# A change to a kernel

A Trainium2 kernel in raw Bass. Each change is traced through the code before it is run; then its result is given, and at the end why.

## The inputs

From the reference program:

~~~python
kernel_name = 'mk_perceiver_d1_seqx_r4_dd0b7d'
~~~

The reference program's inputs, by name, type and shape:

~~~text
x: float32 [16, 64, 256]
ctx_1024: float32 [16, 1601, 256]
L0_xattn_Wq: float32 [256, 512]
L0_xattn_Wk: float32 [256, 512]
L0_xattn_Wv: float32 [256, 512]
L0_xattn_Wo: float32 [512, 256]
L0_xattn_bo: float32 [256]
L0_attn_Wq: float32 [256, 256]
L0_attn_bq: float32 [256]
L0_attn_Wk: float32 [256, 256]
L0_attn_bk: float32 [256]
L0_attn_Wv: float32 [256, 256]
L0_attn_bv: float32 [256]
L0_attn_Wo: float32 [256, 256]
L0_attn_bo: float32 [256]
L0_ffn_w_gate: float32 [1024, 256]
L0_ffn_w_up: float32 [1024, 256]
L0_ffn_w_down: float32 [256, 1024]
~~~

## The kernel

This version passes the check below. Parts that the changes do not touch are left out, as marked.

~~~python
from contextlib import ExitStack
import concourse.bass as bass
from concourse import mybir
F32 = mybir.dt.float32
F32R = mybir.dt.float32r
BF16 = mybir.dt.bfloat16
ACT = mybir.ActivationFunctionType
ALU = mybir.AluOpType
AX = mybir.AxisListType
P = 128
BANK = 512
ROUND = 1.5 * 2.0 ** 23
MASKED = -1e30
def perceiver_layer(nc, a, out):
    NB, S, D = a["x"].shape
    M = a["ctx_nat"].shape[1]
    HID = a["xWq"].shape[1]
    DH = 64
    NH = HID // DH
    SCALE = DH ** -0.5
    KD = D // P
    NJ = NH // 2
# ... lines 23 to 30 left out
    ROWS = NB * S
    RT = ROWS // P
# ... lines 33 to 35 left out
    AH, AD = 16, D // 16
    HO = P // AD
    F = a["w_gate"].shape[1]
    FT = F // P
    QMAX, QEPS = 127.0, 1e-5
    assert (KD, len(CH), NG, NQ, RT) == (2, NC, 4, BANK, 8) and NC == 4 and NB % 2 == 0
    x_rows = a["x"].rearrange("b s d -> (b s) d").rearrange("(r p) d -> p r d", p=P)
    out_rows = out.rearrange("b s d -> (b s) d").rearrange("(r p) d -> p r d", p=P)
    with ExitStack() as ctx:
        def sb(name, shape, dt=F32):
# ... lines 46 to 52 stand in the diff
        ident = sb("ident", [P, P])
        ident16 = sb("ident16", [P, P], BF16)
        xs = sb("xs", [P, RT, D])
        heads = sb("heads", [P, NJ, ROWS])
        wk_hi = sb("wk_hi", [P, NJ, D], F32R)
        wk_lo = sb("wk_lo", [P, NJ, D], F32R)
# ... lines 59 to 71 left out
        prob = sb("prob", [P, 2, NJ, M])
# ... lines 73 to 77 left out
        rinv = sb("rinv", [P, 2, NJ])
        stats = sb("stats", [P, RT, 6])
# ... lines 80 to 87 left out
        xnT, wq = (prob1[:, at:at + KD * n].rearrange("p (k r) -> p k r", k=KD)
                   for at, n in ((RT * D, ROWS), (RT * D + KD * ROWS, HID)))
        PW = 2 * P
        up8 = sb("up8", [P, KD * F], BF16)
        w_q8 = [heads[:, :, 0:PW].bitcast(BF16), up8[:, :].rearrange("p (n c) -> p n c", n=NJ),
                heads[:, :, PW:2 * PW].bitcast(BF16)]
        bias_qkv = sb("bias_qkv", [P, 3, KD])
        bias_q = sb("bias_q", [P, KD])
# ... lines 96 to 101 stand in the diff
        w_mean = sb("w_mean", [P, 3])
        w_scale = sb("w_scale", [P, 3])
        hid_k = sb("hid_k", [P, 3])
        prob0 = prob[:, 0, :, :].rearrange("p j m -> p (j m)")
        w_raw = [prob0[:, n * KD * F:(n + 1) * KD * F] for n in range(3)]
        sq_raw = raw_t[:, :, :, :].rearrange("p a k n -> p a (k n)")
        ct_hi_f = ct_hi[:, :, :].rearrange("p k m -> p (k m)")
        ct_lo_f = ct_lo[:, :, :].rearrange("p k m -> p (k m)")
        def parts_at(m, n):
            return tuple(f[:, m:m + n * D].rearrange("p (k d) -> p k d", k=n) for f in (ct_hi_f, ct_lo_f))
# ... lines 112 to 124 stand in the diff
        xn_f = both[:, :, at:at + D]
        relu = both[:, :, at:at + F]
# ... lines 127 to 134 stand in the diff
        def pair_parts(at, n, w):
            return tuple(f[:, at:at + n * w].rearrange("p (k r) -> p k r", k=n) for f in (cn_hi_f, cn_lo_f))
        h_in = pair_parts(0, NJ, PW)
# ... lines 138 to 151 stand in the diff
        mv_p = sb("mv_p", [P, 2, 2, 2])
        var_p = sb("var_p", [P, 2, 2])
        rstd_p = sb("rstd_p", [P, 2, 2])
        spare = sb("spare", [P, 4])
        (amax, aclip, ainv, ascale, a2, c_h, hmax, hraw, habs, hinv, hscale, out_k) = (
            sb(name, [P, 2]) for name in ("amax", "aclip", "ainv", "ascale", "a2", "c_h", "hmax", "hraw", "habs", "hinv",
                                          "hscale", "out_k"))
        wkT = prob[:, 0, 1, 0:NJ * D].rearrange("p (k n) -> p k n", k=NJ)
# ... lines 160 to 198 left out
        ot_ok = sem("ot_ok")
        heads_ok = sem("heads_ok")
# ... lines 201 to 216 stand in the diff
        masks_ok = sem("masks_ok")
        causal_ok = sem("causal_ok")
# ... lines 219 to 223 left out
        wclip_ok = sem("wclip_ok")
        wround_ok = sem("wround_ok")
        wq8_ok = sem("wq8_ok")
        hidk_ok = sem("hidk_ok")
# ... lines 228 to 235 stand in the diff
        def starts(b):
            return isinstance(b, int) and b == 0
# ... lines 238 to 240 left out
        block = ctx.enter_context(nc.Block())
# ... lines 242 to 327 left out
        def _(pool):
# ... lines 329 to 366 left out
            for h in range(2):
                here = slice(h * RT // 2, (h + 1) * RT // 2)
# ... lines 369 to 386 left out
            pool.tensor_tensor(xs[:, :, :], xs[:, :, :], bo_bc.unsqueeze(1).broadcast_to([P, RT, D]),
                               ALU.add).then_inc(bo_ok, 1)
# ... lines 389 to 396 left out
            def split_square(n, slot_):
                pool.wait_ge(sq_hi_ok, n + 1)
                pool.tensor_tensor(ct_lo_f[:, n * 4 * D:(n + 1) * 4 * D], sq_raw[:, slot_, :],
                                   ct_hi_f[:, n * 4 * D:(n + 1) * 4 * D].bitcast(F32), ALU.subtract
                                   ).then_inc(sq_lo_ok, 1)
            split_square(0, 0)
            split_n(NB - 1, 1)
            split_square(1, 1)
# ... lines 405 to 414 stand in the diff
            def rstd_of(n, stage, p):
                pool.wait_ge(T["var" + stage], p + 1)
                pool.tensor_tensor(rstd_p[:, n, :], var_p[:, n, :], nhalf[:, 0:2], ALU.pow).then_inc(T["rstd" + stage], 1)
            def keep_x(p):
                pool.tensor_copy(xs[:, bass.ds(p * 2, 2), :], x_f).then_inc(T["kept"], 1)
            def add_bias(p):
                pool.wait_ge(T["xn1"], p * 2 + 2)
                if not starts(p):
                    pool.wait_ge(T["xn2"], p * 2)
# ... lines 424 to 433 stand in the diff
                add_bias(i + 1)
            rstd_of(1, "2", RT // 2 - 1)
            keep_x(RT // 2 - 1)
        @block.scalar
        def _(act):
            def split_t(b, c, scored):
# ... lines 440 to 443 left out
                act.activation(ct_hi[:, :, lo:hi], raw_t[:, c % 2, :, 0:hi - lo], ACT.Copy).then_inc(t_hi_ok, 1)
            def split_n(b, g, read):
# ... lines 446 to 450 left out
                act.activation(cn_hi[0:n, lo:hi, :], raw_n[0:n, g % 2, 0:hi - lo, :], ACT.Copy).then_inc(n_hi_ok, 1)
            def exps(b, par, j):
                act.wait_ge(nmax_ok, b * 3 + max(j, 1))
                act.activation(prob[:, par, j, :], prob[:, par, j, :], ACT.Exp, bias=nmax[:, par, j:j + 1],
                               scale=1.0, accum_out=rsum[:, par, j:j + 1]).then_inc(exp_ok, 1)
# ... lines 456 to 468 left out
            def heads_in(p):
                act.activation(h_in[0], heads[:, :, bass.ds(p * PW, PW)], ACT.Copy).then_inc(T["heads_hi"], 1)
# ... lines 471 to 543 left out
            def round_weights(n):
                act.wait_ge(wscale_ok, 1)
                act.activation(w_raw[n], w_raw[n], ACT.Copy, bias=ROUND, scale=w_scale[:, n:n + 1]).then_inc(wround_ok, 1)
            round_weights(0)
            split_acc(NB - 1, 1)
            round_weights(1)
# ... lines 550 to 590 stand in the diff
                    act.activation(hid[:, t, :], hid[:, t, :], ACT.Copy, bias=ROUND, scale=hscale[:, t:t + 1]
                                   ).then_inc(T["hround"], 1)
            def split_o(p):
                act.wait_ge(T["ot"], p + 1)
                for k in range(KD):
                    act.activation(oT[0][:, k, :], a_ps[1][:, k * PW:(k + 1) * PW], ACT.Identity,
                                   bias=bias_qkv[:, 2, k:k + 1], scale=1.0).then_inc(T["ot_hi"], 1)
# ... lines 598 to 610 stand in the diff
                    take_gate(pf)
                    square_gate(pf)
                if pa is not None:
                    exp_turn(pa)
                if pa is not None:
                    split_o(pa)
                if pf is not None:
# ... lines 618 to 625 left out
        def _(dve):
# ... lines 627 to 648 left out
            def place_q(pair, m):
# ... lines 650 to 652 left out
                for h in range(2):
                    rows = slice(h * DH, (h + 1) * DH)
                    q = heads[rows, tiles_, bass.ds(pair * 2 * S, 2 * S)].rearrange("p j (b q) -> p j b q", b=2)
                    here = slice(h * S, (h + 1) * S)
# ... lines 657 to 682 left out
            def heads_in(p):
                src = heads[:, :, bass.ds(p * PW, PW)]
                dve.wait_ge(T["heads_hi"], p + 1)
                dve.tensor_tensor(h_in[1], src, h_in[0].bitcast(F32), ALU.subtract).then_inc(T["heads_lo"], 1)
# ... lines 687 to 765 left out
            dve.wait_ge(q_out, 2 * NJ)
# ... lines 767 to 775 left out
            def weights_q(n):
                dve.wait_ge(wround_ok, n + 1)
                dve.tensor_scalar(w_q8[n], w_raw[n].rearrange("p (n c) -> p n c", n=NJ), ROUND - 1.0, ROUND, ALU.max, ALU.subtract).then_inc(wclip_ok, 1)
                dve.wait_ge(wclip_ok, n + 1)
                dve.tensor_scalar(w_q8[n], w_q8[n], 1.0, None, ALU.min).then_inc(wq8_ok, 1)
            def statistics(n, stage, p, x):
# ... lines 782 to 790 stand in the diff
            def normalise_rows(n, stage, p, x, xn_):
                dve.wait_ge(T["rstd" + stage], p + 1)
                for t in range(2):
                    dve.tensor_scalar(xn_[:, t, :], x[:, t, :], mv_p[:, n, t, 0:1], rstd_p[:, n, t:t + 1],
                                      ALU.subtract, ALU.mult).then_inc(T["xn" + stage], 1)
            def add_cross(p, banks=a_ps):
                if not starts(p):
                    dve.wait_ge(T["bias"], p)
                for t in range(2):
                    dve.wait_ge(T["y1"], p * 2 + (t + 1))
                    dve.tensor_tensor(x_a[:, t, :].unsqueeze(1), banks[2 * t][:, 0:D].unsqueeze(1),
                                      xs[:, bass.ds(p * 2 + t, 1), :], ALU.add).then_inc(T["x1"], 1)
            def split_x(p):
# ... lines 804 to 852 stand in the diff
                    dve.scalar_tensor_tensor(out=oT[1][:, k, :], in0=a_ps[1][:, k * PW:(k + 1) * PW],
                                             scalar=bias_qkv[:, 2, k:k + 1], in1=oT[0][:, k, :].bitcast(F32),
                                             op0=ALU.add, op1=ALU.subtract).then_inc(T["ot_lo"], 1)
            def add_attention(p):
                dve.wait_ge(T["bias"], p + 1)
                for t in range(2):
                    dve.wait_ge(T["y2"], p * 2 + (t + 1))
                    dve.tensor_tensor(x_f[:, t, :], a_ps[3 - 2 * t][:, 0:D], x_f[:, t, :], ALU.add).then_inc(T["x2"], 1)
# ... lines 861 to 867 stand in the diff
                    dve.wait_ge(T["xn2"], p * 2 + (t + 1))
                    dve.tensor_reduce(amax[:, t:t + 1], xn_f[:, t, :], AX.X, ALU.max, apply_absolute_value=True
# ... lines 870 to 873 left out
                dve.reciprocal(ainv[:, :], aclip[:, :]).then_inc(T["ainv"], 1)
                dve.wait_ge(T["ainv"], p + 1)
                dve.tensor_scalar(ascale[:, :], ainv[:, :], QMAX, None, ALU.mult).then_inc(T["ascale"], 1)
                dve.wait_ge(T["ascale"], p + 1)
# ... lines 878 to 886 stand in the diff
                dve.scalar_tensor_tensor(out=c_h[:, :], in0=a2[:, :], scalar=hid_k[:, 1:2], in1=aclip[:, :],
                                         op0=ALU.mult, op1=ALU.mult).then_inc(T["c"], 1)
            def hidden(p):
# ... lines 890 to 901 stand in the diff
                dve.wait_ge(T["hmax"], p * 2 + 2)
                dve.wait_ge(T["c"], p + 1)
                dve.tensor_tensor(hraw[:, :], hmax[:, :], c_h[:, :], ALU.mult).then_inc(T["hraw"], 1)
                dve.wait_ge(T["hraw"], p + 1)
                dve.tensor_scalar(habs[:, :], hraw[:, :], QEPS, None, ALU.max).then_inc(T["habs"], 1)
                dve.wait_ge(T["habs"], p + 1)
                dve.reciprocal(hinv[:, :], habs[:, :]).then_inc(T["hinv"], 1)
                dve.wait_ge(T["hinv"], p + 1)
# ... lines 910 to 919 stand in the diff
                for t in range(2):
                    dve.wait_ge(T["y3"], p * 2 + (t + 1))
                    dve.scalar_tensor_tensor(out=xs[:, bass.ds(p * 2 + t, 1), :], in0=f_ps[2 * t + 1][:, 0:D].unsqueeze(1),
                                             scalar=out_k[:, t:t + 1], in1=xs[:, bass.ds(p * 2 + t, 1), :],
                                             op0=ALU.mult, op1=ALU.add).then_inc(T["x3"], 1)
            def step(pa, pf):
# ... lines 926 to 940 stand in the diff
                if pf is None:
                    add_cross(pa + 1, f_ps)
                    statistics(0, "1", pa + 1, x_a)
                    normalise_rows(0, "1", pa + 1, x_a, xn_a)
                    dve.wait_ge(T["heads_lo"], 2)
                    weights_q(2)
                if pf is not None:
                    hidden(pf)
                if pa is not None:
                    take_outputs(pa)
                if pf is not None:
                    hidden_scales(pf)
# ... lines 953 to 959 stand in the diff
                        normalise_rows(0, "1", pa + 1, x_a, xn_a)
                if pf is None:
                    split_x(pa + 1)
                if pa is not None:
                    add_attention(pa)
                    statistics(1, "2", pa, x_f)
                    if pf is not None and not is_last(pa):
# ... lines 967 to 972 stand in the diff
            statistics(0, "1", 0, x_a)
            normalise_rows(0, "1", 0, x_a, xn_a)
# ... lines 975 to 977 left out
            dve.scalar_tensor_tensor(out=hid_k[:, 0:1], in0=w_mean[:, 0:1], scalar=QMAX ** -3, in1=w_mean[:, 0:1],
                                     op0=ALU.mult, op1=ALU.mult).then_inc(hidk_ok, 1)
            dve.wait_ge(hidk_ok, 1)
# ... lines 981 to 990 stand in the diff
                step(i + 1, i)
            step(RT // 2 - 1, RT // 2 - 2)
            step(None, RT // 2 - 1)
        @block.tensor
        def _(pe):
            def fold_q(pair, g):
                m, k = g // KD, g % KD
                if k == 0:
                    pe.wait_ge(qs_ok, pair * 4 + (2 * m + 2))
                if g >= 2:
                    pe.wait_ge(qp_lo_ok, pair * NG_Q + (g - 1))
                for j in (2 * m, 2 * m + 1):
                    for i, (w, q) in enumerate(((wk_hi, qs_hi), (wk_hi, qs_lo), (wk_lo, qs_hi))):
                        last = pe.matmul(pair_ps[g % 2][:, j % 2, :, :], w[:, j, k * P:(k + 1) * P], q[:, j, :, :],
                                         start=(j == 2 * m and i == 0), stop=(i == 2), skip_group_check=True)
                last.then_inc(qp_ok, 1)
            def scores(b, par, pair, n, first):
# ... lines 1008 to 1018 left out
                for i, (q, c_t) in enumerate(parts):
                    for k in range(KD):
                        last = pe.matmul(o, q[:, par, k, j * P:(j + 1) * P], c_t[:, k, lo:lo + w],
                                         start=(i == 0 and k == 0), stop=(i == 2 and k == KD - 1))
                last.then_inc(score_ok, 1)
            def turn(b, par, t):
# ... lines 1025 to 1027 left out
                for j in range(NJ):
                    last = pe.transpose(turn_ps[s][0:n, j * P:(j + 1) * P], prob[:, par, j, t * P:t * P + n],
                                        ident[:, :])
                last.then_inc(turn_ok, 1)
            def pv(b, par, t):
# ... lines 1033 to 1037 left out
                for k in range(KD):
                    parts = ((cn_hi, pt_hi), (cn_hi, pt_lo), (cn_lo, pt_hi))
                    for i, (c_n, p_t) in enumerate(parts):
                        last = pe.matmul(acc_ps[par][k][:, :], c_n[0:n, t, k * P:(k + 1) * P], p_t[0:n, s, :],
                                         start=(t == 0 and i == 0), stop=(t == NT - 1 and i == 2),
                                         skip_group_check=True)
                last.then_inc(pv_ok, 1)
            def head_outputs(pair):
                pe.wait_ge(acc_lo_ok, pair * 2 * KD + 2 * KD)
                for j in range(NJ):
                    for i, (w, s) in enumerate(((wv_hi, acc_hi), (wv_hi, acc_lo), (wv_lo, acc_hi))):
                        for k in range(KD):
                            last = pe.matmul(pair_ps[j // 2][:, j % 2, :, :], w[:, k, j * P:(j + 1) * P],
# ... lines 1051 to 1091 left out
            def project_q(h, js):
                pe.wait_ge(xt_out, (h + 1) * RT // 2)
                for j in js:
                    if h == 0 and j >= 2 or j == 3:
                        pe.wait_ge(q_out, h * NJ + (j - 1))
                    for k in range(KD):
                        last = pe.matmul(q_bank(h, j)[:, :], wq[:, k, j * P:(j + 1) * P],
# ... lines 1099 to 1124 left out
            def project(o, moving, weights, nk, cols_):
                mh, ml = moving
                wh, wl = weights
                for i, (m, w) in enumerate(((mh, wh), (mh, wl), (ml, wh))):
                    for k in range(nk):
                        last = pe.matmul(o, m[:, k, cols_], w[:, k, :], start=(i == 0 and k == 0),
# ... lines 1131 to 1138 left out
            def turn_x(p):
                pe.wait_ge(T["xn1"], p * 2 + 2)
                for t in range(2):
                    for k in range(KD):
                        last = pe.transpose(a_ps[2][:, k * PW + t * P:k * PW + (t + 1) * P],
                                            xn_a[:, t, k * P:(k + 1) * P], ident[:, :])
                last.then_inc(T["xt"], 1)
            def qkv(p):
                pe.wait_ge(T["xt_lo"], p + 1)
                pe.wait_ge(sq_lo_ok, 3)
                for name, bank, (wh, wl) in (("k_ps", 0, AK), ("q_ps", 2, AQ)):
                    first = True
                    for o in range(KD):
                        for n, (w, x_t) in enumerate(((wh, xT[0]), (wh, xT[1]), (wl, xT[0]))):
                            for k in range(KD):
                                last = pe.matmul(a_ps[bank][:, o * PW:(o + 1) * PW], w[:, k, o * P:(o + 1) * P],
                                                 x_t[:, k, :], start=first, stop=(n == 2 and k == KD - 1),
                                                 skip_group_check=True)
                                first = False
                    last.then_inc(T[name], 1)
                if not starts(p):
                    pe.wait_ge(T["x2"], p * 2)
                for t in range(2):
# ... lines 1162 to 1215 stand in the diff
                                            o_sb[:, t, k * P:(k + 1) * P], ident[:, :])
                last.then_inc(T["ot"], 1)
            def attention_out(p):
                pe.wait_ge(T["ot_lo"], p * 2 + 2)
                for t in range(2):
# ... lines 1221 to 1230 stand in the diff
                    pe.wait_ge(T["ht_out"], p * 2 + (t + 1))
                    for g in range(FT):
                        last = pe.matmul(f_ps[2 * t + 1][:, 0:D], hqT[:, t, g * P:(g + 1) * P],
                                         w_q8[2][:, g // 2, g % 2 * D:(g % 2 + 1) * D], start=(g == 0), stop=(g == FT - 1))
                    last.then_inc(T["y3"], 1)
            def step(pa, pf):
                if pa is not None:
# ... lines 1238 to 1312 left out
~~~

## The check

Each version is built for the chip and then run in the instruction-level simulator with its race detector on. The run must end, and the outputs must be finite and agree with the reference within bounds. A version can fail by a data race, a semaphore race, a deadlock, NaN or inf, wrong values, a read of memory that it has not written, or a refusal by the build. The simulator fills memory that was never written with NaN and refuses most reads of bytes that still belong to an earlier tile.

## Change 1, to the kernel above

~~~diff
--- before.py
+++ after.py
@@ -46,7 +46,8 @@
             return ctx.enter_context(nc.sbuf_tensor(name, shape, dt))
         def sem(name):
             return ctx.enter_context(nc.semaphore(name))
-        ps = [ctx.enter_context(nc.psum_tensor(f"bank{i}", [P, BANK], F32)) for i in range(8)]
+        halves = [ctx.enter_context(nc.psum_tensor(name, [P, 4, BANK], F32)) for name in ("low", "high")]
+        ps = [halves[i // 4][:, i % 4, :] for i in range(8)]
         score_ps, turn_ps = ps[0:2], ps[2:4]
         acc_ps = (ps[4:6], ps[6:8])
         misc_ps = ps[6:8]
@@ -96,6 +97,8 @@
         causal2 = sb("causal2", [P, 2, S])
         causal = sb("causal", [P, S], BF16)
         own = sb("own", [P, HO])
+        own2 = sb("own2", [P, 2])
+        bias_k2 = sb("bias_k2", [P, KD, 2])
         ones = sb("ones", [P, P])
         w_abs = sb("w_abs", [P, 3, 2])
         w_sum = sb("w_sum", [P, 3])
@@ -112,13 +115,14 @@
         WO1, (AQ, AK, AV, AO) = parts_at(0, NJ), (parts_at(NJ * D + i * KD * D, KD) for i in range(4))
         both = prob[:, :, :, :].rearrange("p t j m -> p t (j m)")
         x_a = both[:, :, 0:D]
-        q_sb = both[:, 0, D:D + KD * PW].rearrange("p (t o r) -> p t o r", t=2, o=KD)
-        k_sb = both[:, 1, D:D + KD * PW].rearrange("p (t o r) -> p t o r", t=2, o=KD)
-        at = D + KD * PW
-        k_blk = both[:, :, at:at + 4 * BANK].rearrange("p t (n h k) -> p t n h k", n=4, h=HO)
+        at = D
+        q_sb = both[:, :, at:at + KD * P].rearrange("p t (o r) -> p t o r", o=KD)
+        at += KD * P
+        k2 = both[:, :, at:at + 4 * P].rearrange("p t (o b j k) -> p t o b j k", o=KD, b=2, j=2)
+        at += 4 * P
         pT = both[:, :, at:at + AH * S].rearrange("p t (g r) -> p t g r", g=FT)
-        at += 4 * BANK
-        soft = both[:, :, at:at + AH * S].rearrange("p t (h k) -> p t h k", h=AH)
+        at += AH * S
+        soft = both[:, :, at:at + AH * S]
         at += AH * S
         x_f = both[:, :, at:at + D]
         at += D
@@ -127,8 +131,7 @@
         hid = both[:, :, at + F:at + 2 * F]
         at += 2 * F
         xn_a = both[:, :, at:at + D]
-        xq8 = both[:, :, at:at + D].bitcast(BF16)
-        xq, xqT = xq8[:, :, 0:D], xq8[:, :, D:2 * D]
+        xqT = both[:, :, at:at + D].bitcast(BF16)[:, :, 0:D]
         assert at + D <= NJ * M
         cn_hi_f = cn_hi[:, :, :].rearrange("p t d -> p (t d)")
         cn_lo_f = cn_lo[:, :, :].rearrange("p t d -> p (t d)")
@@ -138,14 +141,15 @@
         xT = pair_parts(NJ * PW, KD, PW)
         oT = pair_parts((NJ + KD) * PW, KD, PW)
         raw_n_f = raw_n[:, :, :, :].rearrange("p a t d -> p (a t d)")
-        VC = 4 * AD + 2
-        v_blk = raw_n_f[:, 0:2 * FT * VC].rearrange("p (t g c) -> p t g c", t=2, g=FT)
-        o_sb = raw_n_f[:, 2 * FT * VC:2 * FT * VC + 2 * D].rearrange("p (t d) -> p t d", t=2)
-        at = 2 * FT * VC + 2 * D
+        VC = 2 * AD + 2
+        VW = 4 * FT * VC
+        v_blk = raw_n_f[:, 0:VW].rearrange("p (t b g c) -> p t b g c", t=2, b=2, g=FT)
+        o_sb = raw_n_f[:, VW:VW + 2 * D].rearrange("p (t d) -> p t d", t=2)
+        at = VW + 2 * D
         bo2_bc = raw_n_f[:, at:at + D]
-        hq8 = sq_raw.bitcast(BF16)
-        hq, hqT = hq8[:, :, 0:F], hq8[:, :, F:2 * F]
+        hqT = sq_raw.bitcast(BF16)[:, :, 0:F]
         a_ps, f_ps = ps[0:4], ps[4:8]
+        a_all, f_all = halves
         nmax_a = sb("nmax_a", [P, 2, AH])
         rinv_a = sb("rinv_a", [P, 2, AH])
         stats_p = sb("stats_p", [P, 2, 2, 6])
@@ -201,16 +205,18 @@
         zero_q = sem("zero_q")
         T = {name: sem("t_" + name) for name in (
             "heads_hi", "heads_lo", "y1", "x1", "stats1", "mv1", "var1", "rstd1", "xn1", "xt", "xt_hi", "xt_lo",
-            "k_ps", "q_ps", "v_ps", "k_sb", "q_sb", "k_act", "k_dve", "v_sb", "score", "smax", "shifted", "exp",
+            "k_ps", "q_ps", "v_ps", "k2", "q_sb", "v_sb", "score", "smax", "shifted", "exp",
             "turned", "turned_out", "pv", "rinv", "o", "ot", "ot_hi", "ot_lo", "y2", "bias",
             "x2", "kept", "stats2", "mv2", "var2", "rstd2", "xn2", "amax", "aclip", "ainv", "ascale",
-            "xround", "xq", "xqt", "xqt_out", "gate", "up", "relu", "relu2", "hid", "hmax", "a2", "c", "hraw", "habs",
-            "hinv", "hscale", "out_k", "hround", "hq", "ht", "ht_out", "y3", "x3")}
+            "xround", "xqt", "xqt_out", "gate", "up", "relu", "relu2", "hid", "hmax", "a2", "c", "hraw", "habs",
+            "hinv", "hscale", "out_k", "hround", "ht", "ht_out", "y3", "x3")}
         ld_sq = [sem(f"ld_sq{n}") for n in range(3)]
         ld_f = [sem(f"ld_f{n}") for n in range(3)]
         ld_b = sem("ld_b")
         ld_bo2 = sem("ld_bo2")
         biasq_ok = sem("biasq_ok")
+        own2_ok = sem("own2_ok")
+        biask_ok = sem("biask_ok")
         sq_hi_ok = sem("sq_hi_ok")
         sq_lo_ok = sem("sq_lo_ok")
         zero_v = sem("zero_v")
@@ -228,8 +234,6 @@
         bo_ok = sem("bo_ok")
         def is_last(p):
             return isinstance(p, int) and p == RT // 2 - 1
-        ACT_HEADS = 5
-        keys = k_sb.rearrange("p t o (b s) -> p t (o b) s", b=2)
         PAIRS = NB // 2
         def q_bank(h, j):
             return score_ps[0] if h == 1 and j == 0 else misc_ps[j % 2]
@@ -405,10 +409,10 @@
             split_n(NB - 1, 2)
             split_n(NB - 1, 3)
             pool.wait_ge(n_lo_ok, NB * NG)
-            pool.memset(raw_n_f[:, 0:2 * FT * VC], 0.0).then_inc(zero_v, 1)
+            pool.memset(raw_n_f[:, 0:VW], 0.0).then_inc(zero_v, 1)
             pool.wait_ge(zero_v, 1)
             for h in range(2):
-                pool.memset(v_blk[h * S:(h + 1) * S, :, :, 4 * AD + h:4 * AD + h + 1], 1.0).then_inc(zero_v, 1)
+                pool.memset(v_blk[h * S:(h + 1) * S, :, :, :, 2 * AD + h:2 * AD + h + 1], 1.0).then_inc(zero_v, 1)
             pool.wait_ge(zero_v, 3)
             split_square(2, 0)
             pool.wait_ge(ld_bo2, 16)
@@ -424,10 +428,15 @@
                     pool.wait_ge(T["kept"], p)
                 pool.tensor_tensor(x_f, x_a, bo2_bc.unsqueeze(1).broadcast_to([P, 2, D]), ALU.add
                                    ).then_inc(T["bias"], 1)
+            def heads_in(p):
+                pool.wait_ge(T["heads_hi"], p + 1)
+                pool.tensor_tensor(h_in[1], heads[:, :, bass.ds(p * PW, PW)], h_in[0].bitcast(F32), ALU.subtract
+                                   ).then_inc(T["heads_lo"], 1)
             rstd_of(0, "1", 0)
             pool.wait_ge(wq8_ok, 2)
             add_bias(0)
             with pool.Fori(0, RT // 2 - 1) as i:
+                heads_in(i + 1)
                 rstd_of(0, "1", i + 1)
                 rstd_of(1, "2", i)
                 keep_x(i)
@@ -550,41 +559,49 @@
             act.wait_ge(ld_b, 48)
             act.activation(bias_q[:, :], bias_qkv[:, 0, :], ACT.Copy, scale=AD ** -0.5).then_inc(biasq_ok, 1)
             act.wait_ge(biasq_ok, 1)
+            act.wait_ge(biask_ok, KD)
+            act.wait_ge(zero_v, 3)
             def split_x(p):
                 act.wait_ge(T["xt"], p + 1)
                 act.activation(xT[0], a_ps[2][:, :].rearrange("p (k r) -> p k r", k=KD), ACT.Copy).then_inc(T["xt_hi"], 1)
             def take_qk(p):
-                for name, o_sb_, bank, bias, scale in (("k", k_sb, 0, bias_qkv[:, 1, :], 1.0),
-                                                       ("q", q_sb, 2, bias_q[:, :], AD ** -0.5)):
-                    act.wait_ge(T[name + "_ps"], p + 1)
-                    for o in range(KD):
-                        act.activation(o_sb_[:, :, o, :], a_ps[bank][:, o * PW:(o + 1) * PW].rearrange("p (t r) -> p t r", t=2),
-                                       ACT.Identity, bias=bias[:, o:o + 1], scale=scale).then_inc(T[name + "_sb"], 1)
-                    if name == "k":
-                        act.wait_ge(T["k_sb"], p * 2 + 2)
-                        for h in range(ACT_HEADS):
-                            act.activation(k_blk[:, :, :, h, :], keys, ACT.Copy, scale=own[:, h:h + 1]
-                                           ).then_inc(T["k_act"], 1)
+                act.wait_ge(T["k_ps"], p + 1)
+                for o in range(KD):
+                    for j in range(2):
+                        act.activation(k2[:, :, o, :, j, :],
+                                       a_ps[0][:, o * PW:(o + 1) * PW].rearrange("p (t b s) -> p t b s", t=2, b=2),
+                                       ACT.Identity, bias=bias_k2[:, o, j:j + 1], scale=own2[:, j:j + 1]
+                                       ).then_inc(T["k2"], 1)
+                act.wait_ge(T["q_ps"], p + 1)
+                for o in range(KD):
+                    act.activation(q_sb[:, :, o, :], a_ps[2][:, o * PW:(o + 1) * PW].rearrange("p (t r) -> p t r", t=2),
+                                   ACT.Identity, bias=bias_q[:, o:o + 1], scale=AD ** -0.5).then_inc(T["q_sb"], 1)
+            def take_v(p):
+                for t in range(2):
+                    act.wait_ge(T["v_ps"], p * 2 + (t + 1))
+                    for b in range(2):
+                        for h in range(2):
+                            act.activation(
+                                v_blk[h * S:(h + 1) * S, t, b, :, h * AD:(h + 1) * AD],
+                                a_ps[2 * t + 1][b * S:(b + 1) * S, 0:D].rearrange("p (g h d) -> p g h d", h=2, d=AD)[:, :, h, :],
+                                ACT.Copy).then_inc(T["v_sb"], 1)
             def take_gate(p):
                 for t in range(2):
                     act.wait_ge(T["gate"], p * 2 + (t + 1))
-                    for o in range(2):
-                        act.activation(relu[:, t, o * BANK:(o + 1) * BANK], f_ps[2 * t + o][:, :], ACT.Relu
-                                       ).then_inc(T["relu"], 1)
+                    act.activation(relu[:, t, :].rearrange("p (o n) -> p o n", o=2), f_all[:, 2 * t:2 * t + 2, :], ACT.Relu
+                                   ).then_inc(T["relu"], 1)
             def square_gate(p):
                 for t in range(2):
-                    act.wait_ge(T["relu"], p * 4 + (2 * t + 2))
+                    act.wait_ge(T["relu"], p * 2 + (t + 1))
                     act.activation(relu[:, t, :], relu[:, t, :], ACT.Square).then_inc(T["relu2"], 1)
             def exp_turn(p):
                 for t in range(2):
-                    act.wait_ge(T["shifted"], p * 4 + (2 * t + 2))
-                    act.activation(soft[:, t, :, :], soft[:, t, :, :], ACT.Exp).then_inc(T["exp"], 1)
+                    act.wait_ge(T["shifted"], p * 2 + (t + 1))
+                    act.activation(soft[:, t, :], soft[:, t, :], ACT.Exp).then_inc(T["exp"], 1)
                 for t in range(2):
                     act.wait_ge(T["turned"], p * 2 + (t + 1))
-                    for o in range(2):
-                        act.activation(pT[:, t, 4 * o:4 * o + 4, :],
-                                       a_ps[2 * t + o][:, :].rearrange("p (g r) -> p g r", g=4), ACT.Copy
-                                       ).then_inc(T["turned_out"], 1)
+                    act.activation(pT[:, t, :, :].rearrange("p (n g) r -> p n (g r)", n=2),
+                                   a_all[:, 2 * t:2 * t + 2, :], ACT.Copy).then_inc(T["turned_out"], 1)
             def round_hidden(p):
                 act.wait_ge(T["hscale"], p + 1)
                 for t in range(2):
@@ -598,13 +615,15 @@
             def take_hq(p):
                 for t in range(2):
                     act.wait_ge(T["ht"], p * 2 + (t + 1))
-                    act.activation(hqT[:, t, :], f_ps[2 * t][:, :].bitcast(BF16), ACT.Copy).then_inc(T["ht_out"], 1)
+                    act.activation(hqT[:, t, :].rearrange("p (o n) -> p o n", o=2), f_all[:, 2 * t:2 * t + 2, :],
+                                   ACT.Copy, bias=-ROUND).then_inc(T["ht_out"], 1)
             def step(pa, pf):
                 if pa is not None:
                     split_x(pa)
                     if pf is None:
                         round_weights(2)
                     take_qk(pa)
+                    take_v(pa)
                 if pa is not None and not is_last(pa):
                     heads_in(pa + 1)
                 if pf is not None:
@@ -782,9 +801,9 @@
                 for t in range(2):
                     dve.wait_ge(T["x" + stage], p * 2 + (t + 1))
                     dve.bn_stats(stats_p[:, n, t, :], x[:, t, :]).then_inc(T["stats" + stage], 1)
-                for t in range(2):
-                    dve.wait_ge(T["stats" + stage], p * 2 + (t + 1))
-                    dve.memset(spare[:, n * 2 + t:n * 2 + t + 1], 0.0)
+                dve.wait_ge(T["stats" + stage], p * 2 + 2)
+                dve.memset(spare[:, n:n + 1], 0.0)
+                for t in range(2):
                     dve.bn_aggr(mv_p[:, n, t, :], stats_p[:, n, t, :]).then_inc(T["mv" + stage], 1)
                 dve.wait_ge(T["mv" + stage], p * 2 + 2)
                 dve.tensor_scalar(var_p[:, n, :], mv_p[:, n, :, 1], EPS, None, ALU.add).then_inc(T["var" + stage], 1)
@@ -804,49 +823,28 @@
                 dve.wait_ge(T["xt_hi"], p + 1)
                 dve.tensor_tensor(xT[1], a_ps[2][:, :].rearrange("p (k r) -> p k r", k=KD), xT[0].bitcast(F32),
                                   ALU.subtract).then_inc(T["xt_lo"], 1)
-            def take_k(p):
-                dve.wait_ge(T["k_sb"], p * 2 + 2)
-                for h in range(ACT_HEADS, HO):
-                    dve.tensor_scalar(k_blk[:, :, :, h, :], keys, own[:, h:h + 1], None, ALU.mult).then_inc(T["k_dve"], 1)
-            def take_v(p):
-                for t in range(2):
-                    dve.wait_ge(T["v_ps"], p * 2 + (t + 1))
-                    for b in range(2):
-                        for h in range(2):
-                            dve.tensor_scalar(
-                                v_blk[h * S:(h + 1) * S, t, :, (2 * b + h) * AD:(2 * b + h + 1) * AD],
-                                a_ps[2 * t + 1][b * S:(b + 1) * S, 0:D].rearrange("p (g h d) -> p g h d", h=2, d=AD)[:, :, h, :],
-                                1.0, None, ALU.mult).then_inc(T["v_sb"], 1)
             def take_scores_a(p):
-                for t in range(2):
-                    dve.wait_ge(T["score"], p * 2 + (t + 1))
-                    for o in range(2):
-                        dve.tensor_reduce(nmax_a[:, t, o * HO:(o + 1) * HO],
-                                          a_ps[2 * t + o][:, :].rearrange("p (h k) -> p h k", h=HO),
-                                          AX.X, ALU.max, negate=True).then_inc(T["smax"], 1)
-                    for o in range(2):
-                        dve.wait_ge(T["smax"], p * 4 + (2 * t + o + 1))
-                        dve.tensor_tensor(soft[:, t, o * HO:(o + 1) * HO, :],
-                                          a_ps[2 * t + o][:, :].rearrange("p (h k) -> p h k", h=HO),
-                                          nmax_a[:, t, o * HO:(o + 1) * HO].unsqueeze(2).broadcast_to([P, HO, S]),
-                                          ALU.add).then_inc(T["shifted"], 1)
+                dve.wait_ge(T["score"], p + 1)
+                for t in range(2):
+                    sums = a_all[:, :, t * 2 * P:(t + 1) * 2 * P].rearrange("p a (h k) -> p a h k", k=S)
+                    dve.tensor_reduce(nmax_a[:, t, :].rearrange("p (a h) -> p a h", a=4), sums, AX.X, ALU.max, negate=True
+                                      ).then_inc(T["smax"], 1)
+                    dve.wait_ge(T["smax"], p * 2 + (t + 1))
+                    dve.tensor_tensor(soft[:, t, :].rearrange("p (a h k) -> p a h k", a=4, k=S), sums,
+                                      nmax_a[:, t, :].rearrange("p (a h) -> p a h", a=4).unsqueeze(3)
+                                      .broadcast_to([P, 4, 4, S]), ALU.add).then_inc(T["shifted"], 1)
             def take_outputs(p):
                 for t in range(2):
                     dve.wait_ge(T["pv"], p * 2 + (t + 1))
-                    for o in range(2):
-                        sums = a_ps[2 * t + o][:, 0:4 * VC].rearrange("p (g c) -> p g c", c=VC)
-                        dve.reciprocal(rinv_a[:, t, o * HO:(o + 1) * HO].rearrange("p (g h) -> p g h", h=2),
-                                       sums[:, :, 4 * AD:VC]).then_inc(T["rinv"], 1)
-                    for o in range(2):
-                        dve.wait_ge(T["rinv"], p * 4 + (2 * t + o + 1))
-                        for b in range(2):
-                            rows = slice(b * S, (b + 1) * S)
-                            sums = a_ps[2 * t + o][rows, 0:4 * VC].rearrange("p (g c) -> p g c", c=VC)
-                            dve.tensor_tensor(
-                                o_sb[rows, t, o * P:(o + 1) * P].rearrange("p (g h d) -> p g h d", h=2, d=AD),
-                                sums[:, :, 2 * b * AD:2 * (b + 1) * AD].rearrange("p g (h d) -> p g h d", h=2),
-                                rinv_a[rows, t, o * HO:(o + 1) * HO].rearrange("p (g h) -> p g h", h=2).unsqueeze(3)
-                                .broadcast_to([S, 4, 2, AD]), ALU.mult).then_inc(T["o"], 1)
+                    sums = a_ps[2 * t][:, 0:FT * VC].rearrange("p (g c) -> p g c", c=VC)
+                    dve.reciprocal(rinv_a[:, t, :].rearrange("p (g h) -> p g h", h=2),
+                                   sums[:, :, 2 * AD:VC]).then_inc(T["rinv"], 1)
+                    dve.wait_ge(T["rinv"], p * 2 + (t + 1))
+                    dve.tensor_tensor(
+                        o_sb[:, t, :].rearrange("p (g h d) -> p g h d", h=2, d=AD),
+                        sums[:, :, 0:2 * AD].rearrange("p g (h d) -> p g h d", h=2),
+                        rinv_a[:, t, :].rearrange("p (g h) -> p g h", h=2).unsqueeze(3).broadcast_to([P, FT, 2, AD]),
+                        ALU.mult).then_inc(T["o"], 1)
             def split_o(p):
                 dve.wait_ge(T["ot_hi"], p * 2 + 2)
                 for k in range(KD):
@@ -861,7 +859,7 @@
             def take_xq(p):
                 for t in range(2):
                     dve.wait_ge(T["xqt"], p * 2 + (t + 1))
-                    dve.tensor_scalar(xqT[:, t, :], f_ps[2 * t + 1][:, :].bitcast(BF16)[:, 0:D], 1.0, None, ALU.mult
+                    dve.tensor_scalar(xqT[:, t, :], f_ps[2 * t + 1][:, 0:D], ROUND, None, ALU.subtract
                                       ).then_inc(T["xqt_out"], 1)
             def quantise_x(p):
                 for t in range(2):
@@ -878,9 +876,6 @@
                 for t in range(2):
                     dve.tensor_scalar(xn_f[:, t, :], xn_f[:, t, :], ascale[:, t:t + 1], ROUND, ALU.mult, ALU.add
                                       ).then_inc(T["xround"], 1)
-                for t in range(2):
-                    dve.wait_ge(T["xround"], p * 2 + (t + 1))
-                    dve.tensor_scalar(xq[:, t, :], xn_f[:, t, :], ROUND, None, ALU.subtract).then_inc(T["xq"], 1)
             def scale_of_hidden(p):
                 dve.tensor_tensor(a2[:, :], aclip[:, :], aclip[:, :], ALU.mult).then_inc(T["a2"], 1)
                 dve.wait_ge(T["a2"], p + 1)
@@ -890,12 +885,10 @@
                 for t in range(2):
                     dve.wait_ge(T["relu2"], p * 2 + (t + 1))
                     dve.wait_ge(T["up"], p * 2 + (t + 1))
-                    for o in range(2):
-                        here = slice(o * BANK, (o + 1) * BANK)
-                        dve.tensor_tensor(hid[:, t, here], f_ps[2 * t + o][:, :], relu[:, t, here], ALU.mult
-                                          ).then_inc(T["hid"], 1)
-                for t in range(2):
-                    dve.wait_ge(T["hid"], p * 4 + (2 * t + 2))
+                    dve.tensor_tensor(hid[:, t, :].rearrange("p (o n) -> p o n", o=2), f_all[:, 2 * t:2 * t + 2, :],
+                                      relu[:, t, :].rearrange("p (o n) -> p o n", o=2), ALU.mult).then_inc(T["hid"], 1)
+                for t in range(2):
+                    dve.wait_ge(T["hid"], p * 2 + (t + 1))
                     dve.tensor_reduce(hmax[:, t:t + 1], hid[:, t, :], AX.X, ALU.max, apply_absolute_value=True
                                       ).then_inc(T["hmax"], 1)
             def hidden_scales(p):
@@ -910,10 +903,6 @@
                 dve.scalar_tensor_tensor(out=hscale[:, :], in0=hinv[:, :], scalar=QMAX, in1=c_h[:, :],
                                          op0=ALU.mult, op1=ALU.mult).then_inc(T["hscale"], 1)
                 dve.tensor_scalar(out_k[:, :], habs[:, :], hid_k[:, 2:3], None, ALU.mult).then_inc(T["out_k"], 1)
-            def quantise_hidden(p):
-                for t in range(2):
-                    dve.wait_ge(T["hround"], p * 2 + (t + 1))
-                    dve.tensor_scalar(hq[:, t, :], hid[:, t, :], ROUND, None, ALU.subtract).then_inc(T["hq"], 1)
             def add_ffn(p):
                 dve.wait_ge(T["out_k"], p + 1)
                 dve.wait_ge(T["kept"], p + 1)
@@ -926,15 +915,8 @@
                 if pf is not None:
                     normalise_rows(1, "2", pf, x_f, xn_f)
                     quantise_x(pf)
-                if pa is not None:
-                    take_k(pa)
                 if pf is not None:
                     take_xq(pf)
-                if pa is not None:
-                    take_v(pa)
-                    if not is_last(pa):
-                        heads_in(pa + 1)
-                if pf is not None:
                     scale_of_hidden(pf)
                 if pa is not None:
                     take_scores_a(pa)
@@ -953,7 +935,6 @@
                 if pa is not None:
                     split_o(pa)
                 if pf is not None:
-                    quantise_hidden(pf)
                     if pa is not None and not is_last(pa):
                         add_cross(pa + 1)
                         statistics(0, "1", pa + 1, x_a)
@@ -967,6 +948,12 @@
                         split_x(pa + 1)
                 if pf is not None:
                     add_ffn(pf)
+            dve.wait_ge(masks_ok, 6)
+            dve.tensor_reduce(own2[:, :], own[:, :].rearrange("p (a j) -> p j a", j=2), AX.X, ALU.add).then_inc(own2_ok, 1)
+            dve.wait_ge(ld_b, 48)
+            dve.wait_ge(own2_ok, 1)
+            for o in range(KD):
+                dve.tensor_scalar(bias_k2[:, o, :], own2[:, :], bias_qkv[:, 1, o:o + 1], None, ALU.mult).then_inc(biask_ok, 1)
             weights_q(0)
             split_acc(NB - 1, 1)
             add_cross(0)
@@ -981,10 +968,8 @@
             dve.tensor_tensor(hid_k[:, 1:2], hid_k[:, 0:1], w_mean[:, 1:2], ALU.mult).then_inc(hidk_ok, 1)
             dve.tensor_scalar(hid_k[:, 2:3], w_mean[:, 2:3], 1.0 / QMAX, None, ALU.mult).then_inc(hidk_ok, 1)
             dve.wait_ge(hidk_ok, 3)
-            dve.wait_ge(masks_ok, 6)
             for h in range(2):
                 dve.tensor_copy(causal[h * S:(h + 1) * S, :], causal2[h * S:(h + 1) * S, h, :]).then_inc(causal_ok, 1)
-            dve.wait_ge(zero_v, 3)
             dve.wait_ge(bo_ok, 1)
             step(0, None)
             with dve.Fori(0, RT // 2 - 2) as i:
@@ -1162,54 +1147,59 @@
                     project(a_ps[2 * t + 1][:, 0:D], xT, AV, KD, of_tile(t)).then_inc(T["v_ps"], 1)
             def turn_xq(p):
                 for t in range(2):
-                    pe.wait_ge(T["xq"], p * 2 + (t + 1))
+                    pe.wait_ge(T["xround"], p * 2 + (t + 1))
                     for k in range(KD):
-                        last = pe.transpose(f_ps[2 * t + 1][:, :].bitcast(BF16)[:, k * P:(k + 1) * P],
-                                            xq[:, t, k * P:(k + 1) * P], ident16[:, :])
+                        last = pe.transpose(f_ps[2 * t + 1][:, k * P:(k + 1) * P], xn_f[:, t, k * P:(k + 1) * P],
+                                            ident[:, :])
                     last.then_inc(T["xqt"], 1)
             def inner(p, m, name, ts=(0, 1)):
                 for t in ts:
                     if m == 0:
                         pe.wait_ge(T["xqt_out"], p * 2 + (t + 1))
                     else:
-                        pe.wait_ge(T["relu"], p * 4 + (2 * t + 2))
+                        pe.wait_ge(T["relu"], p * 2 + (t + 1))
                     for o in range(2):
                         for k in range(KD):
                             last = pe.matmul(f_ps[2 * t + o][:, :], xqT[:, t, k * P:(k + 1) * P],
                                              w_q8[m][:, 2 * k + o, :], start=(k == 0), stop=(k == KD - 1))
                     last.then_inc(T[name], 1)
             def scores_a(p):
-                for t in range(2):
-                    if t == 0:
-                        pe.wait_ge(causal_ok, 2)
-                        pe.wait_ge(T["k_act"], p * ACT_HEADS + ACT_HEADS)
-                        pe.wait_ge(T["k_dve"], p * (HO - ACT_HEADS) + (HO - ACT_HEADS))
-                        pe.wait_ge(T["q_sb"], p * 2 + 2)
-                    pe.wait_ge(T["v_sb"], p * 8 + (4 * t + 4))
+                pe.wait_ge(causal_ok, 2)
+                pe.wait_ge(T["k2"], p * 4 + 4)
+                pe.wait_ge(T["q_sb"], p * 2 + 2)
+                pe.wait_ge(T["v_sb"], p * 8 + 8)
+                for a in range(4):
+                    pe.matmul(a_ps[a][:, :], ident16[:, :], causal[:, :].unsqueeze(1).broadcast_to([P, HO, S]),
+                              start=True, stop=False, skip_group_check=True)
+                for t in range(2):
                     for o in range(KD):
-                        pe.matmul(a_ps[2 * t + o][:, :], ident16[:, :],
-                                  causal[:, :].unsqueeze(1).broadcast_to([P, HO, S]), start=True, stop=False,
-                                  skip_group_check=True)
                         for b in range(2):
-                            last = pe.matmul(a_ps[2 * t + o][b * S:(b + 1) * S, :], q_sb[:, t, o, b * S:(b + 1) * S],
-                                             k_blk[:, t, 2 * o + b, :, :], start=False, stop=True, skip_group_check=True)
-                    last.then_inc(T["score"], 1)
+                            for a in range(4):
+                                rows = slice(a * 2 * AD, (a + 1) * 2 * AD)
+                                last = pe.matmul(a_ps[a][b * S:(b + 1) * S, (2 * t + o) * P:(2 * t + o + 1) * P],
+                                                 q_sb[rows, t, o, b * S:(b + 1) * S], k2[rows, t, o, b, :, :],
+                                                 start=False, stop=True, skip_group_check=True)
+                last.then_inc(T["score"], 1)
             def turn_soft(p, ts):
+                pe.wait_ge(T["shifted"], p * 2 + 2)
                 for t in ts:
                     pe.wait_ge(T["exp"], p * 2 + (t + 1))
                     for g in range(FT):
                         last = pe.transpose(a_ps[2 * t + g // 4][:, g % 4 * P:(g % 4 + 1) * P],
-                                            soft[:, t, 2 * g:2 * g + 2, :], ident[:, :])
+                                            soft[:, t, g * P:(g + 1) * P], ident[:, :])
                     last.then_inc(T["turned"], 1)
             def values(p):
                 for t in range(2):
-                    pe.wait_ge(T["turned_out"], p * 4 + (2 * t + 2))
-                    for g in range(FT):
-                        last = pe.matmul(a_ps[2 * t + g // 4][:, g % 4 * VC:(g % 4 + 1) * VC], pT[:, t, g, :],
-                                         v_blk[:, t, g, :], start=(g % 4 == 0), stop=True, skip_group_check=True)
+                    pe.wait_ge(T["turned_out"], p * 2 + (t + 1))
+                    for b in range(2):
+                        for g in range(FT):
+                            pair = g % KD * 4 + g // KD
+                            last = pe.matmul(a_ps[2 * t][b * S:(b + 1) * S, pair * VC:(pair + 1) * VC],
+                                             pT[:, t, g, b * S:(b + 1) * S], v_blk[:, t, b, pair, :],
+                                             start=(g == 0), stop=True, skip_group_check=True)
                     last.then_inc(T["pv"], 1)
             def turn_o(p):
-                pe.wait_ge(T["o"], p * 8 + 8)
+                pe.wait_ge(T["o"], p * 2 + 2)
                 for t in range(2):
                     for k in range(KD):
                         last = pe.transpose(a_ps[1][:, k * PW + t * P:k * PW + (t + 1) * P],
@@ -1221,10 +1211,10 @@
                     project(a_ps[3 - 2 * t][:, 0:D], oT, AO, KD, of_tile(t)).then_inc(T["y2"], 1)
             def turn_hq(p):
                 for t in range(2):
-                    pe.wait_ge(T["hq"], p * 2 + (t + 1))
+                    pe.wait_ge(T["hround"], p * 2 + (t + 1))
                     for g in range(FT):
-                        last = pe.transpose(f_ps[2 * t][:, :].bitcast(BF16)[:, g * P:(g + 1) * P],
-                                            hq[:, t, g * P:(g + 1) * P], ident16[:, :])
+                        last = pe.transpose(f_ps[2 * t + g // 4][:, g % 4 * P:(g % 4 + 1) * P],
+                                            hid[:, t, g * P:(g + 1) * P], ident[:, :])
                     last.then_inc(T["ht"], 1)
             def ffn_out(p):
                 for t in range(2):
~~~

### Trace

1. Hunks in order.
- PSUM: eight bank tensors become `halves` "low" and "high", each [P,4,512].
- `own2` and `bias_k2` are added.
- The overlays in `both` are re-laid: q_sb, k2, pT, soft, x_f, xn_f, relu, hid, xn_a, xqT.
- `v_blk`, `o_sb` and `bo2_bc` move in raw_n, and hqT moves in sq_raw.
- Semaphores k_sb, k_act, k_dve, xq and hq go; k2, own2_ok and biask_ok arrive.
- Pool: `heads_in` for pairs 1..3, and a new memset width.
- ACT: k2 and q copies, take_v, two-bank gate, turned and hq copies.
- DVE: one spare memset, four-bank scores, a single `take_outputs` form; quantise_hidden, take_k and take_v go; the own2/bias_k2 prologue is added.
- PE: fp32 turns of xn_f and hid, row-tiled scores, and values split by b.

2. Constants. KD=2 gives D=256. AD=16, HO=8, AH=16, S=64 (two sequences per 128 rows). The relu view is two BANKs wide, so F=1024 and FT=8. RT=8 gives four pairs.

3. Do the score operands mean the same heads? `own2[p,j]` sums own over heads of parity j. Rows a*32..a*32+31 hold heads 2a and 2a+1 of block o, so k2 masked by j gives head 8o+2a+j. The output goes to a_ps[a], columns (2t+o)*128 + j*64 + k. The bias is own2*bias_k, matching scale=own2. This closes.

4. Do the row tiles collide? The Trainium skill says different row tiles may not write one bank at once. Tile a writes only bank a, for both b. The preceding causal matmul uses all rows and sets the bits, so the later `start=False` writes add. This closes on `a_ps[a][b * S:(b + 1) * S, ...]`.

5. Is the order of heads kept to the values? soft index is a*256+(2o+j)*64+k, so turn g = 2a+o. `pair = g % KD * 4 + g // KD` is 4o+a, heads 8o+2a and 8o+2a+1. v_blk's g covers heads 2g and 2g+1, the same. VC=34, and 8*34=272 columns fit one bank. Start at g=0 clears the two quadrants of that b, and later pairs overwrite cleared columns. This closes.

6. Bank overlap between engines. DVE reads all four a banks for t=0 and t=1, and PE turns wait `T["shifted"], p * 2 + 2`. ACT reads banks 0,1 or 2,3 after its own turned count, and values(t) waits turned_out. turn_o waits `T["o"], p * 2 + 2`. Closed. For f banks, turn_hq writes 2t and 2t+1 after hround, hence after hid, and ffn_out waits ht_out. Closed.

7. Counts: k2 makes 2*2=4 per pair, waited p*4+4; v_sb makes 8, waited p*8+8; relu, shifted, smax, turned_out, rinv, o and hid each make 2, waited at p*2+.... They agree. PE and ACT step lines partly left out could hold other waits, and no claim rests on them.

8. Does Pool's `heads_in` deadlock? In trip i=0 it waits heads_hi 2, incremented by ACT in step(0) after take_v(0), which needs nothing from Pool beyond add_bias(0) and earlier. Trip 1 waits heads_hi 3, from ACT step(1,0) after take_v(1); v_ps(1) needs x2 of pair 0 (bias 0 already given), and xn1(1) needs rstd1(1), given in trip 0. Closed. weights_q(2) still waits heads_lo 2, so Pool has read heads[PW:2PW] before w_q8[2] overwrites it.

9. Quantised paths. xn_f holds ROUND+int, is turned as fp32, and ROUND is subtracted on the way out; integers within 127 are exact in bf16. relu[:,t] overwrites xn_f[:,t] only after gate, hence after xqt_out. xqT lies in xn_a's bytes; DVE has passed split_x(pa), so turn_x(pa) has read them, and the next xn_a comes after `hidden` waited for up. Closed.

10. Overlay offsets by hand, in fp32 columns of `both`.
- New: x_a 0:256, q_sb 256:512, k2 512:1024, pT 1024:2048, soft 2048:3072, x_f 3072:3328, relu 3328:4352, hid 4352:5376, xn_a 5376:5632.
- Before: x_a to 256, q/k to 768, k_blk to 2816, soft to 3840, x_f to 4096, relu and hid to 6144, xn_a 6144:6400.
- The same memory holds `w_raw[n] = prob0[:, n*KD*F:(n+1)*KD*F]`: n=0 is 0:2048, n=1 is 2048:4096, n=2 is 4096:6144.
- `both[:,0]` is prob0. Before, xn_a began exactly where w_raw[2] ended; now xn_a, t=0, lies wholly inside w_raw[2].

11. Is w_raw[2] still live when xn_a is written? ACT runs `round_weights(2)` in step(0,None), after split_x(0). split_x(0) waits xt(0), which follows the DVE prologue `normalise_rows(0, "1", 0, x_a, xn_a)`. So columns 5376:5632 are already replaced when rounding reads them. Then DVE in step(0,None) runs `normalise_rows(0, "1", pa + 1, x_a, xn_a)`, then `dve.wait_ge(T["heads_lo"], 2)` and `weights_q(2)`. The bytes read there hold unrounded xn_a of pair 1.

12. What value results? `max(xn, ROUND-1) - ROUND` gives -1, and min with 1 keeps -1. Columns 1280:1536 of w_raw[2] are block g=5 of eight, so 128 of 1024 hidden features get weight -1 for every output column instead of their ternary values. ffn_out uses w_q8[2] for g=5 in every pair.

13. Would a race be reported first? xn_a(0) is ordered before ACT's rounding by xn1, xt. Rounding precedes take_qk on ACT, whose k2 increments lead to score, which DVE waits for before writing xn_a(1); the weights_q(2) read is on DVE after its xn1 writes, with the y1/heads_lo waits elsewhere. PE's turn_x(1) only reads. The load into w_raw[2] must precede the scale used by `round_weights(0)`, though the load lines are left out. The overwrite is ordered, and all values stay finite.

14. Other overlays: soft and x_f lie in w_raw[1] and k2 and pT in w_raw[0]. add_bias(0) waits wq8_ok 2, and k2 follows xn1(0), after weights_q(0). relu and hid come only from step(1,0), after weights_q(2). Only xn_a is misplaced.

15. Forecast: the damage at columns 5376:5632 is certain on every schedule, silent and finite, and changes an eighth of the output projection's contraction. A race on the same bytes through an unseen load or reduction is the lesser possibility. Wrong values are expected.

Verdict before the run: it gives wrong values (chance of passing: 4 in 100).

### Result

The version failed with a data race.

~~~text
RaceCondition: Single-core race (core 0)
READ(prob) without proper synchronization with prior op WRITE(prob) which is DVE instruction #877, but this READ is only synchronized with DVE instructions through #876.
Prior Instruction I-2236 : DVE TensorScalarPtr wait:S[t_rstd1]>=2 out=[dt.float32@prob_set+5376:[[12808, 128], [1, 256]]] in=[dt.float32@prob_set:[[12808, 128], [1, 256]], dt.float32@mv_p_set:[[8, 128], [1, 1]], dt.float32@rstd_p_set:[[4, 128], [1, 1]]] op0=AluOpType.subtract reverse0=False op1=AluOpType.mult reverse1=False apply_transpose=False is_tensor_scalar_addr=False is_scalar_tensor_tensor=False is_tensor_tensor_scan=False negate_second_output=False  update:S[t_xn1]++1
Current Instruction I-2240 : DVE TensorScalarPtr wait:S[wround_ok]>=3 out=[dt.bfloat16@heads_set+512:[[8192, 128], [2048, 4], [1, 512]]] in=[dt.float32@prob_set+4096:[[12808, 128], [1, 2048]], 12582911, 12582912] op0=AluOpType.max reverse0=False op1=AluOpType.subtract reverse1=False apply_transpose=False is_tensor_scalar_addr=False is_scalar_tensor_tensor=False is_tensor_tensor_scan=False negate_second_output=False  update:S[wclip_ok]++1
~~~

## Trying a fix

Steps 10 and 11 found it: `xn_a` (+5376, I-2236) lies inside `w_raw[2]` (+4096, count 2048, I-2240). Against step 13, DVE program order alone does not order #877 before the read. `xn_a` must start beyond column 6144, keeping the compact views; a wait would keep overwritten weights.

~~~diff
--- before.py
+++ after.py
@@ -130,5 +130,5 @@
         relu = both[:, :, at:at + F]
         hid = both[:, :, at + F:at + 2 * F]
-        at += 2 * F
+        at = 3 * KD * F
         xn_a = both[:, :, at:at + D]
         xqT = both[:, :, at:at + D].bitcast(BF16)[:, :, 0:D]
~~~

`xn_a` and `xqT` start at 3 * 2 * 1024 = 6144, the end of `w_raw[2]` and the place `xn_a` had before. They end by 6400; the stride 12808 gives 6404 columns per half, so the assertion holds. `relu` and `hid` are still first written after `weights_q(2)`. No semaphore count moves. The remaining risk is a second fault in the later steps, such as Pool's `heads_in` or the row-tiled scores, which the early race hid. Chance of passing: 88 in 100.

The patched version passed the check.

The run confirms that moving `xn_a` and `xqT` clears the race and that the outputs agree; the patched version was not run on a chip. The patch cures the fault, adds no wait and keeps the rest of the change. It gives up part of the compact layout: no view of the pair steps uses columns 5376:6144, which in the first half of `prob` hold the end of `w_raw[2]` until `weights_q(2)` has read it. "`xn_a` must start beyond column 6144" is loose by one column: `at = 3 * KD * F` starts it exactly at 6144.

## Why change 1 failed

The deciding rule is from the Trainium skill's page "VectorE: DVE Perf Modes": program order on the vector engine does not make a read after a write safe. Before the change no wait was needed here, because `xn_a` began where `w_raw[2]` ended.

A chip is harmed even if the write lands in time: `xn_a` values replace a block of weights, which quantise to -1 (not run). That page's measurement says one intervening vector instruction removed staleness, and the t=1 normalise stands there, so the certain harm is the overwrite.

The trace in hindsight. Steps 10 to 12 found the overlap and its value effect correctly. Step 13 went wrong: "the weights_q(2) read is on DVE after its xn1 writes, with the y1/heads_lo waits elsewhere", closed by "The overwrite is ordered". It took vector-queue order as completion order. The printed code shows otherwise: `normalise_rows` increments `T["xn1"]`, and neither `dve.wait_ge(T["heads_lo"], 2)` nor `dve.wait_ge(wround_ok, n + 1)` rests on that count. `heads_lo` comes from Pool after `heads_hi`, and the third `wround_ok` comes from `round_weights(2)`, which precedes `take_qk(0)` and so the second `xn_a` write. The kernel itself waits between dependent vector instructions, as in `dve.wait_ge(wclip_ok, n + 1)`. Step 15 then ranked a race as the lesser possibility, and only through unseen lines, although the pair was printed. The race detector meets it before any comparison of outputs. In the patched version the two ranges no longer meet, so this pair needs no wait.

To carry over. When an overlay is re-laid so that two names now share bytes, ask first whether the values under the old name are still needed when the new name is written; if they are, no wait placed after that write helps: either the bytes are kept apart or the write must come after the last read of the old values. If they are not, ask for each write and later read of the shared bytes on the vector engine which semaphore wait or explicit drain covers that write; where none does, the race detector reports the pair although both stand in one queue.
